# A change to a kernel

A Trainium2 kernel in raw Bass. Each change is traced through the code before it is run; then its result is given, and at the end why.

## The inputs

From the reference program:

~~~python
kernel_name = 'mk_flamingo_gated_d2_seqx_r4_0a4cf0'
~~~

The reference program's inputs, by name, type and shape:

~~~text
x: float32 [2, 1024, 256]
ctx_1024: float32 [2, 77, 256]
mask_BxS2_bf0: bool [2, 77]
g_xattn: float32 [2]
g_ffn: float32 [2]
L0_xattn_Wq: float32 [256, 256]
L0_xattn_bq: float32 [256]
L0_xattn_Wk: float32 [256, 256]
L0_xattn_bk: float32 [256]
L0_xattn_Wv: float32 [256, 256]
L0_xattn_bv: float32 [256]
L0_ffn_w_gate: float32 [768, 256]
L0_ffn_w_up: float32 [768, 256]
L0_ffn_w_down: float32 [256, 768]
L1_xattn_Wq: float32 [256, 256]
L1_xattn_bq: float32 [256]
L1_xattn_Wk: float32 [256, 256]
L1_xattn_bk: float32 [256]
L1_xattn_Wv: float32 [256, 256]
L1_xattn_bv: float32 [256]
L1_xattn_Wo: float32 [256, 256]
L1_xattn_bo: float32 [256]
L1_xattn_logit_scale: float32 [16]
L1_xattn_bias_table: float32 [257, 16]
L1_ffn_w_red: float32 [256, 16]
L1_ffn_wg: float32 [8, 16]
L1_ffn_W1: float32 [8, 256, 512]
L1_ffn_b1: float32 [8, 512]
L1_ffn_W2: float32 [8, 512, 256]
L1_ffn_b2: float32 [8, 256]
~~~

## The kernel

This version passes the check below. Parts that the changes do not touch are left out, as marked.

~~~python
import numpy as np
import concourse.bass as bass
from concourse import mybir
from contextlib import ExitStack
F32 = mybir.dt.float32
BF16 = mybir.dt.bfloat16
I16 = mybir.dt.int16
I32 = mybir.dt.int32
U8 = mybir.dt.uint8
ALU = mybir.AluOpType
ACT = mybir.ActivationFunctionType
AX = mybir.AxisListType
ds = bass.ds
P = 128
NB, S, D = 2, 1024, 256
NT = NB * S // P
TB = S // P
KEYS = 77
CH = D // P
H, HD = 16, 16
HK = H * KEYS
HQ = 4
HQK = HQ * KEYS
NQ = H // HQ
VE = 2 * HD
F = 768
FJ = F // P
BLK = 32
QB = 512
NQB = NB * S // QB
HB = QB // 2
E, HID, G = 8, 512, 16
# ... lines 33 to 38 left out
ROW = D + 2
# ... lines 40 to 50 left out
MX, MG, MZ, MU, MP = 1, 2, 3, 4, 5
CSC, K1, V1S, WRT_, WGT_, GMS = 1, 2, 3, 4, 5, 6
class Signals:
    def __init__(self, sem):
# ... lines 55 to 58 left out
        self.ld_l1 = sem("ld_l1")
# ... lines 60 to 68 left out
        self.pool_consts = sem("pool_consts")
# ... lines 70 to 73 left out
        self.k0_ps = sem("k0_ps")
        self.k0_sb = sem("k0_sb")
        self.a0_ps = sem("a0_ps")
        self.a0_sb = sem("a0_sb")
        self.v0_ps = sem("v0_ps")
        self.v0_sb = sem("v0_sb")
# ... lines 80 to 86 stand in the diff
        self.ext_sb = sem("ext_sb")
        self.wrT_sb = sem("wrT_sb")
        self.wss_sb = sem("wss_sb")
        self.wnorm_sb = sem("wnorm_sb")
        self.wgn_sb = sem("wgn_sb")
        self.wgT_sb = sem("wgT_sb")
        self.gm_sb = sem("gm_sb")
# ... lines 94 to 96 left out
        self.wsteps_sb = sem("wsteps_sb")
        self.wround_sb = sem("wround_sb")
        self.wq_sb = sem("wq_sb")
        self.wT_ps = sem("wT_ps")
        self.wT_sb = sem("wT_sb")
        self.mv_a = sem("mv_a")
# ... lines 103 to 109 stand in the diff
        self.xT_sb = sem("xT_sb")
        self.s0_ps = sem("s0_ps")
        self.nmax_a = sem("nmax_a")
        self.p0 = sem("p0")
        self.pT0_ps = sem("pT0_ps")
        self.pT0_sb = sem("pT0_sb")
        self.o0_ps = sem("o0_ps")
        self.x1_done = sem("x1_done")
        self.mv_b = sem("mv_b")
        self.rstd_b = sem("rstd_b")
        self.y_b = sem("y_b")
        self.y2T_ps = sem("y2T_ps")
# ... lines 122 to 128 stand in the diff
        self.gu_sb = sem("gu_sb")
        self.scal_g = sem("scal_g")
        self.sig_done = sem("sig_done")
        self.z_done = sem("z_done")
# ... lines 133 to 139 stand in the diff
        self.x2_done = sem("x2_done")
        self.mv_c = sem("mv_c")
        self.rstd_c = sem("rstd_c")
        self.y_c = sem("y_c")
        self.y3T_ps = sem("y3T_ps")
        self.y3T_sb = sem("y3T_sb")
# ... lines 146 to 199 left out
        self.act_step = sem("act_step")
# ... lines 201 to 205 left out
        self.eng, self.sem, self.base, self.n = eng, sem, 0, 0
# ... lines 207 to 210 left out
    def link(self, ins):
        self.eng.wait_ge(self.sem, self.mark(ins))
    def enter(self, i, per):
        self.done, self.per = self.base + self.n, per
# ... lines 215 to 218 left out
def flamingo_kernel(nc, a, out):
    ctx = ExitStack()
    with ctx:
        def sb(name, shape, dt=F32):
            return ctx.enter_context(nc.sbuf_tensor(name, shape, dt))
        def sem(name):
            return ctx.enter_context(nc.semaphore(name))
        bank = [ctx.enter_context(nc.psum_tensor(f"bank{i}", [P, 512], F32)) for i in range(8)]
        pb = [b[:, :] for b in bank]
        rows_d = nc.dram_tensor("token_rows", [NT * P, ROW], F32).ap()
        ext_d = nc.dram_tensor("bias_by_distance", [H, EXT], F32).ap()
        X = sb("x_rows", [P, NT, ROW])
        YT = sb("yT", [P, CH, NB * S])
        BIGG = sb("big_g", [P, FJ * NB * S])
        BIGU = sb("big_u", [P, FJ * NB * S])
        TMP = sb("tmp", [P, 6144])
        FW = sb("ffn_w", [P, 4608])
        GT = BIGG[:, :].rearrange("p (j n) -> p j n", j=FJ)
        UT_ = BIGU[:, :].rearrange("p (j n) -> p j n", j=FJ)
# ... lines 238 to 248 left out
        ident = sb("ident", [P, P])
        flipb = sb("flipb", [P, P], BF16)
        ones = sb("ones", [P, P])
        onesb = sb("onesb", [P, P], BF16)
        before = sb("before", [P, P], BF16)
        headof = sb("headof", [P, 8])
        expand = part(BIGU, 10880, [H, D])
        mhalf = sb("mhalf", [P, NT])
        half = sb("half", [E, 1])
        warm = sb("warm", [1, 1])
# ... lines 259 to 300 left out
        WUT = part(FW, 0, [P, CH, F])
        WGT = part(FW, CH * F, [P, CH, F])
        WDT = part(FW, 2 * CH * F, [P, FJ, D])
        WNI = part(BIGU, 0, [P, 48, BLK])
        wamax = sb("wamax", [P, 144])
        wscale = sb("wscale", [P, 144])
        wrec = sb("wrec", [P, 144])
        amY = sb("amY", [P, NT // 4])
        amG = sb("amG", [P, NQB * FJ])
        amU = sb("amU", [P, NQB * FJ])
# ... lines 311 to 316 stand in the diff
        nz = part(TMP, 0, [P, 2, HF], I16)
        nu = part(TMP, HF, [P, 2, HF], I16)
        y3 = part(TMP, 0, [P, 4, D])
        WK1 = part(BIGU, 9280, [P, CH, D])
        WV1 = part(BIGU, 9792, [P, CH, D])
# ... lines 322 to 324 left out
        bk1 = sb("bk1", [P, CH])
        bv1 = part(BIGU, 10304, [1, D])
        bo1 = sb("bo1", [P, D])
        ls = sb("ls", [H, 1])
        els = sb("els", [H, 1])
        hscale = sb("hscale", [H, 1])
        cscale = sb("cscale", [P, CH])
        keep8 = sb("keep8", [P, NB * KEYS], U8)
        keep = part(BIGU, 10560, [P, NB * KEYS])
        K1T = sb("k1T", [P, CH, NB * KEYS])
        KBD = sb("k_blockdiag", [P, NB * CH * 8, KEYS])
        V1 = sb("v1", [KEYS, NB * H, VE])
# ... lines 337 to 354 left out
        WR = part(BIGU, 11136, [P, CH, G])
        WRT = part(BIGU, 11168, [G, D])
        wg = sb("wg", [E, G])
        wg2 = sb("wg2", [E, G])
        wgn = sb("wgn", [E, G])
        wss = sb("wss", [E, 3])
        WGNT = sb("wgnT", [G, E])
        GM = sb("gm", [P, CH, 32])
        W1 = part(BIGG, 0, [P, E * CH, HID])
        W2 = part(BIGU, 0, [P, E * HJ, D])
        B1 = part(FW, 0, [P, E * HID])
# ... lines 366 to 417 left out
        def _(sp):
# ... lines 419 to 431 left out
            for n, g in enumerate(("g_xattn", "g_ffn")):
                sp.dma_start(gates[:, 2 * n:2 * n + 2], row(a[g]).to_broadcast([P, 2])).then_inc(s.ld_l0, 16)
# ... lines 434 to 441 left out
            sp.dma_start(WK1, chunks(a["L1_xattn_Wk"])).then_inc(s.ld_l1, 16)
            sp.dma_start(WV1, chunks(a["L1_xattn_Wv"])).then_inc(s.ld_l1, 16)
            sp.dma_start(WQ1[:, :, :], chunks(a["L1_xattn_Wq"])).then_inc(s.ld_l1, 16)
            sp.dma_start(WO1[:, :, :], chunks(a["L1_xattn_Wo"])).then_inc(s.ld_l1, 16)
            sp.dma_start(bq1[:, :], column(a["L1_xattn_bq"]), allow_slow_non_contiguous=True).then_inc(s.ld_l1, 16)
            sp.dma_start(bk1[:, :], column(a["L1_xattn_bk"]), allow_slow_non_contiguous=True).then_inc(s.ld_l1, 16)
            sp.dma_start(bv1, row(a["L1_xattn_bv"])).then_inc(s.ld_l1, 16)
            sp.dma_start(bo1[:, :], row(a["L1_xattn_bo"]).to_broadcast([P, D])).then_inc(s.ld_l1, 16)
            sp.dma_start(ls[:, :], a["L1_xattn_logit_scale"].rearrange("(h a) -> h a", a=1)).then_inc(s.ld_l1, 16)
            mask = a["mask_BxS2_bf0"].rearrange("b k -> (b k)").rearrange("(a n) -> a n", a=1)
            sp.dma_start(keep8[:, :], mask.to_broadcast([P, NB * KEYS])).then_inc(s.ld_l1, 16)
            sp.dma_start(mrow8[:, :], mask).then_inc(s.ld_l1, 16)
            sp.dma_start(WR, chunks(a["L1_ffn_w_red"])).then_inc(s.ld_l1, 16)
            sp.dma_start(wg[:, :], a["L1_ffn_wg"]).then_inc(s.ld_l1, 16)
            sp.dma_start(tab0[:, :], a["L1_xattn_bias_table"][0:1, :]).then_inc(s.ld_l1, 16)
# ... lines 457 to 465 left out
            sp.wait_ge(s.p_done, 2 + 2 * NQB)
# ... lines 467 to 477 left out
            sp.dma_start(B1, row(a["L1_ffn_b1"].rearrange("e h -> (e h)")).to_broadcast([P, E * HID])).then_inc(s.ld_b1, 16)
            sp.wait_ge(s.x3_done, NT)
            sp.dma_start(B2, row(a["L1_ffn_b2"].rearrange("e h -> (e h)")).to_broadcast([P, E * D])).then_inc(s.ld_b2, 16)
            rows_t = rows_d.rearrange("(t p) c -> p t c", p=P)
            sp.wait_ge(s.ln_row, 1)
            sp.dma_start(rows_t[:, 0:TB, :], X[:, 0:TB, :]).then_inc(s.row_stored0, 16)
            sp.dma_start(rows_t[:, TB + NEAR:NT, :], X[:, TB + NEAR:NT, :]).then_inc(s.row_stored1, 16)
            sp.wait_ge(s.ln_row, 2)
            sp.dma_start(rows_t[:, TB:TB + NEAR, :], X[:, TB:TB + NEAR, :]).then_inc(s.row_stored2, 16)
        @block.gpsimd
        def _(pool):
            c = Chain(pool, s.pool_step)
            c.link(pool.memset(ident[:, :], 0.0))
            c.link(pool.memset(ones[:, :], 1.0))
            c.link(pool.affine_select(out=ident[:, :], in_=ident[:, :], compare_op=ALU.not_equal, fill=1.0,
                                      base=0, pattern=[[-1, P]], channel_multiplier=1))
            pool.tensor_copy(onesb[:, :], ones[:, :])
# ... lines 495 to 497 left out
            pool.memset(half[:, :], 0.5)
            pool.memset(warm[:, :], 0.0)
            pool.memset(GM[:, :, :], 0.0)
            pool.memset(mhalf[:, :], -0.5).then_inc(s.consts, 1)
            c.link(pool.affine_select(out=headof[:, :], in_=ones[:, 0:8], compare_op=ALU.is_ge, fill=0.0,
                                      base=0, pattern=[[-HD, 8]], channel_multiplier=1))
            c.link(pool.affine_select(out=headof[:, :], in_=headof[:, :], compare_op=ALU.is_ge, fill=0.0,
                                      base=HD - 1, pattern=[[HD, 8]], channel_multiplier=-1))
            c.link(pool.memset(expand, 1.0))
            c.link(pool.affine_select(out=expand, in_=expand, compare_op=ALU.is_ge, fill=0.0,
                                      base=0, pattern=[[1, D]], channel_multiplier=-HD))
            c.link(pool.affine_select(out=expand, in_=expand, compare_op=ALU.is_ge, fill=0.0,
                                      base=HD - 1, pattern=[[-1, D]], channel_multiplier=HD))
            c.link(pool.affine_select(out=before[:, :], in_=onesb[:, :], compare_op=ALU.is_gt, fill=0.0,
                                      base=0, pattern=[[1, P]], channel_multiplier=-1))
            c.link(pool.affine_select(out=earlier[:, :, :], in_=ones[:, 0:E * E].rearrange("p (a b) -> p a b", a=E),
# ... lines 514 to 525 left out
            pool.tensor_copy(rank[:, :], rank_i).then_inc(s.pool_consts, 1)
            def rstds(t, mv_ready, done, per):
                pool.wait_ge(mv_ready, t + 4)
                pool.sem_inc(s.pool_past, 1)
                c.link(pool.tensor_scalar(ve[:, :], mv[:, :, 1], EPS, None, ALU.add))
                pool.tensor_tensor(rstd[:, :], ve[:, :], mhalf[:, 0:4], ALU.pow).then_inc(done, 1)
            def rstds_of(a, b, ready, done, n):
                pool.wait_ge(ready, n)
                c.link(pool.tensor_scalar(ve4[:, a:b], mv4[:, a:b, 1], EPS, None, ALU.add))
                pool.tensor_tensor(rstd4[:, a:b], ve4[:, a:b], mhalf[:, a:b], ALU.pow).then_inc(done, 1)
            def quantised(n, part_):
                b = slice(48 * n, 48 * (n + 1))
                if part_ == 0:
                    pool.wait_ge(s.wstep_sb, n + 1)
                    if n:
                        pool.wait_ge(s.wq_sb, n)
                    pool.tensor_tensor(WNI, WN[:, b, :], wrec[:, b].unsqueeze(2).to_broadcast([P, 48, BLK]),
                                       ALU.mult).then_inc(s.wsteps_sb, 1)
                else:
                    pool.wait_ge(s.wround_sb, n + 1)
                    (pool.tensor_tensor(WN[:, b, :], WNI, wscale[:, b].unsqueeze(2).to_broadcast([P, 48, BLK]),
                                              ALU.mult)).then_inc(s.wq_sb, 1)
# ... lines 548 to 550 left out
            rstds_a(1)
            for g in range(NT // 4):
                rstds(4 * g, s.mv_b, s.rstd_b, 2)
                if g < 2:
                    rstds_a(g + 2)
                if g == 0:
# ... lines 557 to 570 stand in the diff
            for b in range(NB):
                pool.tensor_copy(mask16[:, b, :].rearrange("p (h k) -> p h k", h=H),
                                 mrow3[:, b, :].unsqueeze(1).to_broadcast([1, H, KEYS]))
            pool.wait_ge(s.y2T_ps, 2 * NQB)
            for k in range(3):
                f3 = far3[:, k, :].rearrange("p (h k) -> p h k", h=H)
                ins = pool.tensor_copy(f3, tab0[:, :].unsqueeze(2).to_broadcast([1, H, KEYS]))
                if k < 2:
                    c.link(ins)
                    c.link(pool.tensor_tensor(tab0[:, :], tab0[:, :], f3[:, :, 0], ALU.subtract))
            ins.then_inc(s.const_sb, 1)
# ... lines 582 to 593 stand in the diff
                for ci in range(CH):
                    n = (b * CH + ci) * 8
                    last = pool.tensor_tensor(KBD[:, n:n + 8, :],
# ... lines 597 to 602 stand in the diff
            with pool.Fori(0, NT // 4) as i:
                c.enter(i, 1)
                rstds(4 * i, s.mv_c, s.rstd_c, 1)
            c.leave(NT // 4)
            pool.wait_ge(s.wo_sb, 1)
            pool.wait_ge(s.y_c, NT)
            pool.tensor_tensor(X[:, :, 0:D], X[:, :, 0:D], bo1[:, :].unsqueeze(1).to_broadcast([P, NT, D]),
                               ALU.add).then_inc(s.bo_added, 1)
# ... lines 611 to 650 left out
        def _(act):
            c = Chain(act, s.act_step)
            def copy(out_, in_, ready, n, done, **k):
                act.wait_ge(ready, n)
                act.activation(out_, in_, ACT.Copy, **k).then_inc(done, 1)
# ... lines 656 to 659 left out
            copy(CTXT, pb[0][:, 0:2 * NB * KEYS].rearrange("p (c n) -> p c n", c=CH), s.ctxT_ps, 1, s.ctxT_sb)
# ... lines 661 to 664 left out
            copy(A0[:, :, :], pb[3][:, 0:2 * NB * KEYS].rearrange("p (c n) -> p c n", c=CH), s.a0_ps, 1, s.a0_sb)
            copy(R0, pb[3][:, 320:320 + NB * KEYS], s.a0_ps, 1, s.a0_sb)
            copy(V0[:, :, :], pb[4][0:KEYS, :].rearrange("p (b n) -> p b n", b=NB), s.v0_ps, 1, s.v0_sb,
                 scale=tg[0:KEYS, 0:1])
            def xT_out(g):
                for ci in range(CH):
                    copy(xTa[:, ci, :], pb[ci], s.xT_ps, CH * g + ci + 1, s.xT_sb)
            def weights0(g):
                act.wait_ge(s.nmax_a, g + 1)
                for u in range(4):
                    act.activation(pa[:, u, :], s0[:, u, :], ACT.Exp, bias=nmax[:, u:u + 1],
                                   accum_out=den[:, g % 2, u:u + 1]).then_inc(s.p0, 1)
            def weights0T(g):
                copy(pTa.rearrange("k u p -> k (u p)"), pb[3][0:KEYS, :], s.pT0_ps, g + 1, s.pT0_sb)
            def y2T_out(g):
                for ci in range(CH):
                    copy(YT[:, ci, g * QB:(g + 1) * QB], pb[6 + ci], s.y2T_ps, CH * g + ci + 1, s.y2T_sb)
# ... lines 682 to 688 left out
            for g in range(NT // 4):
                weights0T(g)
                if g < NT // 4 - 1:
                    weights0(g + 1)
                if g < NT // 4 - 2:
                    xT_out(g + 2)
                if g == 1:
# ... lines 696 to 709 stand in the diff
            for q in range(NQB):
                if q == 1:
                    rounded(1)
                if q == 2:
# ... lines 714 to 729 stand in the diff
            with act.Fori(0, NQB) as q:
                c.enter(q, 2)
                for h in range(2):
                    act.wait_ge(s.z_done, 2 * q + h + 1)
                    n3 = ng[:, h, :].rearrange("p (j n) -> p j n", j=3)
                    c.link(act.activation(n3, GT[:, 3 * h:3 * h + 3, ds(q * QB, QB)], ACT.Copy,
                                          scale=sc[:, 13:14]))
                    act.activation(sig[:, h, :], ng[:, h, :], ACT.Sigmoid, scale=sc[:, 12:13]).then_inc(s.sig_done, 1)
                    for j in range(3 * h, 3 * h + 3):
                        copy(UT_[:, j, ds(q * QB, QB)], pb[j], s.gu_ps, FJ * (NQB + q) + j + 1, s.gu_sb)
            c.leave(NQB)
            act.wait_ge(s.scal_z, 1)
            with act.Fori(0, NQB) as q:
                for h in range(2):
                    act.wait_ge(s.p_done, 2 * q + h + 1)
                    act.activation(nz[:, h, :].rearrange("p (j n) -> p j n", j=3),
                                   GT[:, 3 * h:3 * h + 3, ds(q * QB, QB)], ACT.Copy, scale=sc[:, 15:16])
                    act.wait_ge(s.scal_u, 1)
                    act.activation(nu[:, h, :].rearrange("p (j n) -> p j n", j=3),
                                   UT_[:, 3 * h:3 * h + 3, ds(q * QB, QB)], ACT.Copy,
                                   scale=sc[:, 17:18]).then_inc(s.nzu_done, 1)
            def ints(q):
                copy(UT_[:, :, ds(q * HB, HB)], GT[:, :, ds(q * HB, HB)], s.tq_p, q + 1, s.no_done, bias=-MAGIC)
# ... lines 753 to 758 left out
            def y3_out(q):
                for u in range(4):
                    o = position(4 * q + u) * P
                    ps = pb[u if q == NQB - 1 else 4 + u]
                    copy(YT[:, :, o:o + P], ps[:, 0:D].rearrange("p (c n) -> p c n", c=CH),
                         s.y3T_ps, 4 + 4 * q + u + 1, s.y3T_sb)
            with act.Fori(0, 2 * NQB) as q:
                ints(q)
            for q in range(NQB):
                if q == NQB - 1:
                    queries(0)
                y3_out(q)
            def weightsT(t, m):
                copy(pT[:, m // NQ, (m % NQ) * 512:(m % NQ + 1) * 512], pb[6 + m % 2][0:KEYS, :],
                     s.pT_ps, NQ * t + m + 1, s.pT_sb)
            def heads_out(t, u):
                copy(oT[:, u, :], pb[u], s.oT_ps, t + u + 1, s.oT_sb)
            def attended(t, u):
                copy(attT[:, u, :], pb[5][:, 0:D], s.attT_ps, t + u + 1, s.attT_sb)
            def pair(t, first=False, last=False):
                for k in range(2 * NQ):
                    if k >= 2:
                        weightsT(t, k - 2)
                    elif not first:
                        weightsT(t - 2, k + 6)
# ... lines 784 to 791 left out
                    act.activation(e4, e4, ACT.Exp).then_inc(s.e_exp, 1)
# ... lines 793 to 799 left out
            for k in range(2):
                weightsT(NT - 2, k + 6)
# ... lines 802 to 815 left out
            act.activation(LX, LX, ACT.Exp).then_inc(s.ex_sb, 1)
# ... lines 817 to 850 left out
        def _(dve):
            c = Chain(dve, s.dve_step)
            def stats(tiles, ready, after=None):
                if after is not None:
                    dve.wait_ge(*after)
                    dve.sem_inc(s.dve_past, 1)
                marks = [c.mark(dve.bn_stats(stat[:, u, :], x)) for u, x in enumerate(tiles)]
                dve.wait_ge(s.dve_step, marks[3])
                dve.sem_inc(s.dve_past, 1)
# ... lines 860 to 863 left out
            def rows(t):
                return X[:, ds(t, 1), 0:D].rearrange("p a d -> p (a d)")
            def moments0(g):
# ... lines 867 to 870 left out
                for u in range(4):
                    c.mark(dve.bn_stats(stat0[:, u, :], X[:, 4 * g + u, 0:D]))
# ... lines 873 to 875 left out
            def scores0(g):
# ... lines 877 to 881 left out
                for u in range(4):
                    c.mark(dve.scalar_tensor_tensor(s0[:, u, :], pb[2][:, u * KEYS:(u + 1) * KEYS],
                                                    rstd4[:, 4 * g + u:4 * g + u + 1], R0[:, b * KEYS:(b + 1) * KEYS],
                                                    ALU.mult, ALU.add))
                dve.wait_ge(s.dve_step, c.base + c.n)
                dve.tensor_reduce(nmax[:, :], s0, AX.X, ALU.max, negate=True).then_inc(s.nmax_a, 1)
            def weight_steps(n):
                b = slice(48 * n, 48 * (n + 1))
                c.link(dve.tensor_reduce(wamax[:, b], WN[:, b, :], AX.X, ALU.max, apply_absolute_value=True))
                c.link(dve.tensor_scalar(wscale[:, b], wamax[:, b], 1.0 / 7.0, TINY, ALU.mult, ALU.max))
                dve.reciprocal(wrec[:, b], wscale[:, b]).then_inc(s.wstep_sb, 1)
            def y2_in(g):
# ... lines 894 to 896 left out
                for u in range(4):
                    normalise(u, y2a[:, u, :], X[:, 4 * g + u, 0:D]).then_inc(s.y_b, 1)
                dve.wait_ge(s.y_b, 4 * g + 4)
                c.mark(dve.tensor_reduce(amY[:, g:g + 1], y2a, AX.XY, ALU.max, apply_absolute_value=True))
            dve.wait_ge(s.wq0T_ps, 1)
            c.link(dve.tensor_reduce(wqm, pb[1].rearrange("p (c n) -> p c n", c=CH), AX.X, ALU.add))
# ... lines 903 to 905 left out
            for ci in range(CH):
                ins = dve.tensor_scalar(K0T[:, ci, :], pb[2][:, ci * NB * KEYS:(ci + 1) * NB * KEYS],
                                        bk0[:, ci:ci + 1], D ** -0.5, ALU.add, ALU.mult)
# ... lines 909 to 913 left out
            for g in range(NT // 4):
# ... lines 915 to 917 left out
                c.link(dve.reciprocal(rden[:, :], den[:, g % 2, :]))
                for u in range(4):
                    x = X[:, 4 * g + u, 0:D]
                    dve.wait_ge(s.o0_ps, 4 * g + (2 if u < 2 else 4))
                    dve.scalar_tensor_tensor(x, pb[4 + u // 2][:, u % 2 * D:(u % 2 + 1) * D], rden[:, u:u + 1], x,
                                             ALU.mult, ALU.add).then_inc(s.x1_done, 1)
# ... lines 924 to 933 stand in the diff
                if unit is None:
                    scalar(k, amax, ALU.mult, 1.0 / QMAX, ALU.max, TINY)
                    c.link(dve.reciprocal(sc[:, k + 1:k + 2], sc[:, k:k + 1]))
                else:
                    scalar(k, amax, ALU.mult, unit)
                    scalar(k, sc[:, k:k + 1], ALU.mult, 1.0 / QMAX, ALU.max, TINY)
# ... lines 940 to 947 stand in the diff
                dve.tensor_scalar(YT[:, :, q * QB:(q + 1) * QB], YT[:, :, q * QB:(q + 1) * QB], sc[:, 11:12], MAGIC,
# ... lines 949 to 960 stand in the diff
                c.enter(q, FJ)
                for j in range(FJ):
                    dve.wait_ge(s.gu_sb, FJ + FJ * q + j + 1)
                    c.mark(dve.tensor_reduce(amG[:, ds(FJ * q + j, 1)], GT[:, j, ds(q * QB, QB)], AX.X, ALU.max,
                                             apply_absolute_value=True))
# ... lines 966 to 988 stand in the diff
                dve.wait_ge(s.sig_done, 2 * q + h + 1)
                return c.mark(dve.tensor_scalar(sig[:, h, :], sig[:, h, :], (U16 - 1) / U16, MAGIC / U16,
                                                ALU.min, ALU.add))
            def gated(q, h, mark):
                dve.wait_ge(s.dve_step, mark)
                dve.scalar_tensor_tensor(GT[:, half(h), ds(q * QB, QB)], sig[:, h, :].rearrange("p (j n) -> p j n", j=3),
                                         MAGIC / U16, ng[:, h, :].rearrange("p (j n) -> p j n", j=3),
                                         ALU.subtract, ALU.mult).then_inc(s.z_done, 1)
            def largest_gated(q, h):
                dve.wait_ge(s.z_done, 2 + 2 * q + h + 1)
                c.mark(dve.tensor_reduce(amZ[:, ds(2 * q + h, 1)], GT[:, half(h), ds(q * QB, QB)], AX.XY, ALU.max,
                                         apply_absolute_value=True))
            def largest_up(q, h):
                for j in range(3 * h, 3 * h + 3):
                    dve.wait_ge(s.gu_sb, FJ + FJ * (NQB + q) + j + 1)
                    c.mark(dve.tensor_reduce(amU[:, ds(FJ * q + j, 1)], UT_[:, j, ds(q * QB, QB)], AX.X, ALU.max,
                                             apply_absolute_value=True))
            with dve.Fori(0, NQB) as q:
                c.enter(q, FJ + 4)
# ... lines 1008 to 1015 left out
            c.leave(NQB)
            dve.wait_ge(s.dve_step, c.base)
            dve.tensor_reduce(sc[:, 4:5], amZ[:, :], AX.X, ALU.max).then_inc(s.am_sb, 1)
            dve.tensor_reduce(sc[:, 6:7], amU[:, :], AX.X, ALU.max).then_inc(s.am_sb, 1)
            dve.wait_ge(s.ar_sb, MZ)
            dve.sem_inc(s.p_done, 2)
            step_of(14, sc[:, 5:6], sc[:, 12:13])
            dve.sem_inc(s.scal_z, 1)
            dve.wait_ge(s.ar_sb, MU)
            step_of(16, sc[:, 7:8], sc[:, 10:11])
            dve.sem_inc(s.scal_u, 1)
            scalar(18, sc[:, 14:15], ALU.mult, sc[:, 16:17])
            with dve.Fori(0, NQB) as q:
                c.enter(q, 2)
                for h in range(2):
                    dve.wait_ge(s.nzu_done, 2 * q + h + 1)
                    dve.tensor_tensor(GT[:, half(h), ds(q * QB, QB)], nz[:, h, :].rearrange("p (j n) -> p j n", j=3),
                                      nu[:, h, :].rearrange("p (j n) -> p j n", j=3), ALU.mult).then_inc(s.p_done, 1)
                for h in range(2):
                    dve.wait_ge(s.p_done, 2 + 2 * q + h + 1)
                    c.mark(dve.tensor_reduce(amP[:, ds(2 * q + h, 1)], GT[:, half(h), ds(q * QB, QB)], AX.XY, ALU.max,
                                             apply_absolute_value=True))
            c.leave(NQB)
            dve.wait_ge(s.dve_step, c.base)
            dve.tensor_reduce(sc[:, 8:9], amP[:, :], AX.X, ALU.max).then_inc(s.am_sb, 1)
            dve.wait_ge(s.ar_sb, MP)
            step_of(19, sc[:, 9:10], sc[:, 18:19])
            with dve.Fori(0, 2 * NQB) as q:
                b = GT[:, :, ds(q * HB, HB)]
                dve.tensor_scalar(b, b, sc[:, 20:21], MAGIC, ALU.mult, ALU.add).then_inc(s.tq_p, 1)
            scalar(21, sc[:, 19:20], ALU.mult, tg[:, 2:3])
            with dve.Fori(0, NT // 4) as i:
                c.enter(i, 4)
                t = 4 * i
                for u in range(4):
                    dve.wait_ge(s.dn_ps, t + u + 1)
                    dve.scalar_tensor_tensor(rows(t + u), pb[u][:, 0:D], sc[:, 21:22], rows(t + u),
                                             ALU.mult, ALU.add).then_inc(s.x2_done, 1)
# ... lines 1054 to 1059 left out
            def head_out(t, u):
                dve.wait_ge(s.o_ps, t + u + 1)
                o = pb[u][:, 0:H * VE].rearrange("p (h d) -> p h d", d=VE)
                c.link(dve.reciprocal(rd[:, u, :], o[:, :, HD]))
                dve.tensor_tensor(att[:, u, :].rearrange("p (h d) -> p h d", d=HD), o[:, :, 0:HD],
                                  rd[:, u, :].unsqueeze(2).to_broadcast([P, H, HD]), ALU.mult).then_inc(s.att_sb, 1)
            def residual(t, tile, u):
                dve.wait_ge(s.wo_ps, t + u + 1)
                dve.tensor_tensor(rows(tile + u), pb[5][:, 0:D], rows(tile + u), ALU.add).then_inc(s.x3_done, 1)
            def moments(t, tile):
                dve.wait_ge(s.x3_done, t + 2)
                dve.sem_inc(s.dve_past, 1)
# ... lines 1072 to 1074 left out
                dve.sem_inc(s.dve_past, 1)
# ... lines 1076 to 1079 left out
            def pair(t, before):
                for k in range(2 * NQ):
# ... lines 1082 to 1093 left out
                    dve.tensor_tensor(e_[:, u, hq * HQK:(hq + 1) * HQK].rearrange("p (h k) -> p h k", h=HQ), s4,
                                      m4.unsqueeze(2).to_broadcast([P, HQ, KEYS]), ALU.subtract).then_inc(s.e_sub, 1)
# ... lines 1096 to 1187 left out
            dve.scalar_tensor_tensor(sid, tok, -float(P), gone, ALU.add, ALU.add).then_inc(s.owner_sb, 1)
# ... lines 1189 to 1192 left out
            def bias1(u, i):
                e = dve.value_load(EXPS[0:1, ds(2 * i + u, 1)], min_val=0, max_val=E - 1)
                dve.wait_ge(s.h_ps, 2 * i + u + 1)
                dve.tensor_tensor(hb[:, u, :], pb[2 + u], B1[:, ds(e * HID, HID)], ALU.add).then_inc(s.hb_sb, 1)
# ... lines 1197 to 1199 left out
            def result(u, i, first=False):
# ... lines 1201 to 1206 left out
                dve.scalar_tensor_tensor(res[:, u, :], ob[:, u, :], coef_s[:, ds(2 * i + u, 1)], row[:, 0:D],
                                         ALU.mult, ALU.add).then_inc(s.res_sb, 1)
# ... lines 1209 to 1215 left out
            dve.sem_inc(s.res_sb, 2)
# ... lines 1217 to 1229 left out
        def _(pe):
            def mm(out_, lhsT, rhs, first, last):
                return pe.matmul(out_, lhsT=lhsT, rhs=rhs, start=first, stop=last)
# ... lines 1233 to 1244 left out
            def keysT(ps, w, done):
                for dj in range(CH):
                    for ci in range(CH):
                        ins = mm(ps[:, dj * NB * KEYS:(dj + 1) * NB * KEYS], w[:, ci, dj * P:(dj + 1) * P],
                                 CTXT[:, ci, :], ci == 0, ci == CH - 1)
                ins.then_inc(done, 1)
            def values(ps, w, bias, done):
                for b in range(NB):
                    for ci in range(CH):
                        mm(ps[0:KEYS, b * D:(b + 1) * D], CTXT[:, ci, b * KEYS:(b + 1) * KEYS], w[:, ci, :], ci == 0, False)
                    ins = mm(ps[0:KEYS, b * D:(b + 1) * D], ones[0:1, 0:KEYS], bias, False, True)
                ins.then_inc(done, 1)
            pe.wait_ge(s.ctxT_sb, 1)
            keysT(pb[2], WK0, s.k0_ps)
            values(pb[4], WV0, bv0, s.v0_ps)
            pe.wait_ge(s.wq0T_sb, CH)
            pe.wait_ge(s.k0_sb, 1)
            for ci in range(CH):
                for dj in range(CH):
                    mm(pb[3][:, ci * NB * KEYS:(ci + 1) * NB * KEYS], WQ0T[:, dj, ci * P:(ci + 1) * P], K0T[:, dj, :],
                       dj == 0, dj == CH - 1)
            for dj in range(CH):
                ins = mm(pb[3][:, 320:320 + NB * KEYS], bq0[:, dj:dj + 1].to_broadcast([P, P]), K0T[:, dj, :],
                         dj == 0, dj == CH - 1)
            ins.then_inc(s.a0_ps, 1)
            def transposed(ps, y, done):
                for ci in range(CH):
                    ins = pe.transpose(ps[:, ci * P:(ci + 1) * P], y[:, ci * P:(ci + 1) * P], ident[:, :])
                ins.then_inc(done, 1)
            def x_in(g):
                if g % 2 == 0:
                    pe.wait_ge((s.ld_x, s.ld_x1)[g // 2], 16)
                if g:
                    pe.wait_ge(s.xT_sb, CH * g)
                for ci in range(CH):
                    for u in range(4):
                        ins = pe.transpose(pb[ci][:, u * P:(u + 1) * P], X[:, 4 * g + u, ci * P:(ci + 1) * P], ident[:, :])
                    ins.then_inc(s.xT_ps, 1)
            def scores0(g):
                sl = slice(4 * g // TB * KEYS, (4 * g // TB + 1) * KEYS)
                pe.wait_ge(s.xT_sb, CH * (g + 1))
                if g:
                    pe.wait_ge(s.nmax_a, g)
                for u in range(4):
                    for ci in range(CH):
                        ins = mm(pb[2][:, u * KEYS:(u + 1) * KEYS], xTa[:, ci, u * P:(u + 1) * P], A0[:, ci, sl],
                                 ci == 0, ci == CH - 1)
                ins.then_inc(s.s0_ps, 1)
            def weights0T(g):
                for u in range(4):
                    pe.wait_ge(s.p0, 4 * g + u + 1)
                    ins = pe.transpose(pb[3][0:KEYS, u * P:(u + 1) * P], pa[:, u, :], ident[:, :])
                ins.then_inc(s.pT0_ps, 1)
            def attended0(g):
                pe.wait_ge(s.pT0_sb, g + 1)
                if g:
                    pe.wait_ge(s.x1_done, 4 * g)
                for u in range(4):
                    mm(pb[4 + u // 2][:, u % 2 * D:(u % 2 + 1) * D], pTa[:, u, :], V0[:, 4 * g // TB, :],
                       True, True).then_inc(s.o0_ps, 1)
            def y2_in(g):
# ... lines 1306 to 1308 left out
                for ci in range(CH):
                    for u in range(4):
                        ins = pe.transpose(pb[6 + ci][:, u * P:(u + 1) * P], y2a[:, u, ci * P:(ci + 1) * P], ident[:, :])
# ... lines 1312 to 1315 left out
            scores0(0)
            x_in(1)
            for g in range(NT // 4):
                weights0T(g)
                if g < NT // 4 - 1:
                    scores0(g + 1)
# ... lines 1322 to 1375 stand in the diff
                    for j in range(FJ):
                        pe.wait_ge(s.gu_sb, FJ * (n * NQB + q) + j + 1)
                        for ci in range(CH):
                            ins = mm(pb[j], w[:, ci, j * P:(j + 1) * P], YT[:, ci, ds(q * QB, QB)], ci == 0, ci == CH - 1)
                        ins.then_inc(s.gu_ps, 1)
            def down(q):
                for u in range(4):
# ... lines 1383 to 1386 left out
                    for j in range(FJ):
                        ins = mm(pb[u][:, 0:D], UT_[:, j, t * P:(t + 1) * P], WDT[:, j, :], j == 0, j == FJ - 1)
                    ins.then_inc(s.dn_ps, 1)
            def queries(t):
                for dj in range(CH):
                    for ci in range(CH):
                        ins = mm(pb[4][:, dj * 2 * P:(dj + 1) * 2 * P], WQ1[:, ci, dj * P:(dj + 1) * P],
                                 YT[:, ci, ds(t * P, 2 * P)], ci == 0, ci == CH - 1)
                ins.then_inc(s.q_ps, 2)
            def y3_in(q):
                for u in range(4):
# ... lines 1398 to 1400 left out
                    transposed(pb[u if q == NQB - 1 else 4 + u], y3[:, u, :], s.y3T_ps)
            pe.wait_ge(s.gu_sb, FJ + 2 * FJ * NQB)
            pe.sem_inc(s.y3T_ps, 4)
            for q in range(NQB):
# ... lines 1405 to 1407 left out
            pe.wait_ge(s.y3T_sb, 4 * NQB - 7)
            queries(0)
            y3_in(NQB - 1)
            def scores(b, k, near):
                u, hq = k // NQ, k % NQ
                ps = pb[2 + k % 2][:, 0:HQK]
                cols = slice(hq * HQK, (hq + 1) * HQK)
                ci, n = hq // 2, (b * CH + hq // 2) * 8 + (hq % 2) * HQ
                mm(ps, qT[:, ci, u * P:(u + 1) * P], KBD[:, n:n + HQ, :].rearrange("p h k -> p (h k)"), True, False)
                if near:
                    for m in range(3):
                        mm(ps, flipb[:, :], BN[:, 3 * u + m, cols], False, False)
                ins = mm(ps, onesb[0:1 if near else 4, :], CM[0:1 if near else 4, b, cols], False, True)
                ins.then_inc(s.s_ps, 1)
            def weightsT(t, k):
                u, hq = k // NQ, k % NQ
                pe.wait_ge(s.e_exp, NQ * t + k + 1)
                for h in range(HQ):
                    ins = pe.transpose(pb[6 + k % 2][0:KEYS, h * P:(h + 1) * P],
                                       e_[:, u, hq * HQK + h * KEYS:hq * HQK + (h + 1) * KEYS], ident[:, :])
                ins.then_inc(s.pT_ps, 1)
            def heads(b, t, k):
                u, hq = k // NQ, k % NQ
                pe.wait_ge(s.pT_sb, NQ * t + k + 1)
                for g in range(HQ):
                    h = hq * HQ + g
                    ins = mm(pb[u][g * VE:(g + 1) * VE, hq * P:(hq + 1) * P], V1[:, b * H + h, :],
# ... lines 1435 to 1437 left out
            def tokens_back(t, u):
                pe.wait_ge(s.oT_sb, t + u + 1)
                for hq in range(NQ):
                    ins = pe.transpose(pb[u][:, hq * P:(hq + 1) * P], oT[:, u, hq * P:(hq + 1) * P], ident[:, :])
# ... lines 1442 to 1445 left out
            def project(t, u):
                pe.wait_ge(s.attT_sb, t + u + 1)
                for ci in range(CH):
                    ins = mm(pb[5][:, 0:D], attT[:, u, ci * P:(ci + 1) * P], WO1[:, ci, :], ci == 0, ci == CH - 1)
# ... lines 1450 to 1506 left out
            def logits_back(g):
                pe.wait_ge(s.lT_sb, g + 1)
                pe.transpose(pb[6][:, g * P:(g + 1) * P], lT[:, g % 2, :], ident[:, :]).then_inc(s.lg_ps, 1)
# ... lines 1510 to 1595 left out
~~~

## The check

Each version is built for the chip and then run in the instruction-level simulator with its race detector on. The run must end, and the outputs must be finite and agree with the reference within bounds. A version can fail by a data race, a semaphore race, a deadlock, NaN or inf, wrong values, a read of memory that it has not written, or a refusal by the build. The simulator fills memory that was never written with NaN and refuses most reads of bytes that still belong to an earlier tile.

## Change 1, to the kernel above

~~~diff
--- before.py
+++ after.py
@@ -80,7 +80,6 @@
         self.els_sb = sem("els_sb")
         self.hsc_sb = sem("hsc_sb")
         self.l1_ps = sem("l1_ps")
-        self.csc_sb = sem("csc_sb")
         self.k1_sb = sem("k1_sb")
         self.v1_sb = sem("v1_sb")
         self.kbd_sb = sem("kbd_sb")
@@ -103,7 +102,8 @@
         self.rstd_a = sem("rstd_a")
         self.keep_sb = sem("keep_sb")
         self.slots_sb = sem("slots_sb")
-        self.wn_sb = sem("wn_sb")
+        self.wdT_ps = sem("wdT_ps")
+        self.wdT_sb = sem("wdT_sb")
         self.scal_u = sem("scal_u")
         self.wqm_sb = sem("wqm_sb")
         self.xT_ps = sem("xT_ps")
@@ -122,7 +122,6 @@
         self.y2T_sb = sem("y2T_sb")
         self.am_sb = sem("am_sb")
         self.ar_sb = sem("ar_sb")
-        self.scal_x = sem("scal_x")
         self.tq_y = sem("tq_y")
         self.nq = sem("nq")
         self.gu_ps = sem("gu_ps")
@@ -133,7 +132,6 @@
         self.scal_z = sem("scal_z")
         self.nzu_done = sem("nzu_done")
         self.p_done = sem("p_done")
-        self.scal_p = sem("scal_p")
         self.tq_p = sem("tq_p")
         self.no_done = sem("no_done")
         self.dn_ps = sem("dn_ps")
@@ -311,6 +309,7 @@
         amZ = sb("amZ", [P, 2 * NQB])
         amP = sb("amP", [P, 2 * NQB])
         sc = sb("scalars", [P, 32])
+        diag = sb("diag", [P, P])
         HF = 3 * QB
         ng = part(TMP, 0, [P, 2, HF], I16)
         sig = part(TMP, 2 * HF, [P, 2, HF])
@@ -557,14 +556,15 @@
                     quantised(0, 0)
                 if g == 1:
                     quantised(0, 1)
-            pool.wait_ge(s.ld_l1, 16 * 14)
-            pool.tensor_scalar(keep, keep8[:, :], -1.0, 1.0, ALU.mult, ALU.add).then_inc(s.keep_sb, 1)
+                    pool.wait_ge(s.ld_l1, 16 * 14)
+                    pool.tensor_scalar(keep, keep8[:, :], -1.0, 1.0, ALU.mult, ALU.add).then_inc(s.keep_sb, 1)
+                    pool.wait_ge(s.wss_sb, 1)
+                    pool.tensor_tensor(wss[:, 1:2], wss[:, 0:1], half[:, :], ALU.pow).then_inc(s.wnorm_sb, 1)
             def all_max(n):
                 pool.wait_ge(s.am_sb, n)
                 k = 2 * (n - 1)
                 pool.partition_all_reduce(sc[:, k + 1:k + 2], sc[:, k:k + 1], P,
                                           bass.bass_isa.ReduceOp.max).then_inc(s.ar_sb, 1)
-            all_max(MX)
             quantised(1, 0)
             c.link(pool.tensor_scalar(mrow, mrow8[:, :], NEG, None, ALU.mult))
             mrow3 = mrow.rearrange("p (b k) -> p b k", b=NB)
@@ -582,12 +582,9 @@
             pool.wait_ge(s.ld_ext, 16)
             c.link(pool.tensor_copy(ext[:, 0:MAXD - 1], tabT[:, 0:1].to_broadcast([H, MAXD - 1])))
             pool.tensor_copy(ext[:, MAXD - 1:EXT], tabT[:, 0:EXT - MAXD + 1]).then_inc(s.ext_sb, 1)
-            pool.wait_ge(s.wss_sb, 1)
-            pool.tensor_tensor(wss[:, 1:2], wss[:, 0:1], half[:, :], ALU.pow).then_inc(s.wnorm_sb, 1)
             quantised(1, 1)
             quantised(2, 0)
             quantised(2, 1)
-            all_max(MG)
             pool.wait_ge(s.k1_sb, 1)
             K1B = K1T[:, :, :].rearrange("p c (b k) -> p c b k", b=NB)
             for b in range(NB):
@@ -597,6 +594,7 @@
                                               K1B[:, ci, b, :].unsqueeze(1).to_broadcast([P, 8, KEYS]),
                                               headof[:, :].unsqueeze(2).to_broadcast([P, 8, KEYS]), ALU.mult)
             last.then_inc(s.kbd_sb, 1)
+            all_max(MG)
             all_max(MZ)
             all_max(MU)
             all_max(MP)
@@ -696,14 +694,20 @@
                     rounded(0)
                 if g:
                     y2T_out(g - 1)
-            act.wait_ge(s.ld_l1, 16 * 14)
-            act.activation(els[:, :], ls[:, :], ACT.Exp).then_inc(s.els_sb, 1)
+                if g == 0:
+                    act.wait_ge(s.ld_l1, 16 * 14)
+                    act.activation(els[:, :], ls[:, :], ACT.Exp).then_inc(s.els_sb, 1)
+                if g == NT // 4 - 1:
+                    copy(V1[:, :, 0:HD], pb[1][0:KEYS, :].rearrange("p (n d) -> p n d", d=HD), s.l1_ps, V1S, s.v1_sb)
+                    copy(WRT, pb[2][0:G, 0:D], s.l1_ps, WRT_, s.wrT_sb)
             for g in range(3):
-                copy(FW[:, (3 + g) * 512:(4 + g) * 512], pb[g], s.wT_ps, g + 1, s.wT_sb)
+                copy(FW[:, (3 + g) * 512:(4 + g) * 512], pb[3 + g], s.wT_ps, g + 1, s.wT_sb)
+            copy(WGNT[:, :], pb[2][0:G, D:D + E], s.l1_ps, WGT_, s.wgT_sb)
+            copy(GM[:, :, 0:E], pb[2][:, 2 * D - CH * E:2 * D].rearrange("p (c e) -> p c e", c=CH), s.l1_ps, GMS, s.gm_sb)
             y2T_out(NT // 4 - 1)
+            act.sem_inc(s.gu_sb, FJ)
             for q in range(NQB):
                 copy(YT[:, :, q * QB:(q + 1) * QB], YT[:, :, q * QB:(q + 1) * QB], s.tq_y, q + 1, s.nq, bias=-MAGIC)
-            act.sem_inc(s.gu_sb, FJ)
             act.wait_ge(s.pool_consts, 1)
             def gate_out(q, j):
                 copy(GT[:, j, q * QB:(q + 1) * QB], pb[j], s.gu_ps, FJ * q + j + 1, s.gu_sb)
@@ -714,16 +718,13 @@
                     rounded(2)
                 if q == 2:
                     act.wait_ge(s.wq_sb, 3)
+                if q == 3:
+                    act.activation(warm[:, :], warm[:, :], ACT.Sigmoid)
                 for j in range(FJ):
                     gate_out(q, j)
-            for g in range(6):
-                w = g if g < 3 else g + 3
-                copy(FW[:, w * 512:(w + 1) * 512], pb[(2, 3, 4)[g % 3]], s.wT_ps, 3 + g + 1, s.wT_sb)
-            copy(V1[:, :, 0:HD], pb[7][0:KEYS, :].rearrange("p (n d) -> p n d", d=HD), s.l1_ps, V1S, s.v1_sb)
-            copy(WRT, pb[0][0:G, 0:D], s.l1_ps, WRT_, s.wrT_sb)
-            copy(WGNT[:, :], pb[0][0:G, D:D + E], s.l1_ps, WGT_, s.wgT_sb)
-            copy(GM[:, :, 0:E], pb[1][:, 0:CH * E].rearrange("p (c e) -> p c e", c=CH), s.l1_ps, GMS, s.gm_sb)
-            act.activation(warm[:, :], warm[:, :], ACT.Sigmoid)
+            for g in range(3):
+                copy(FW[:, g * 512:(g + 1) * 512], pb[(6, 7, 0)[g]], s.wT_ps, 3 + g + 1, s.wT_sb)
+            act.wait_ge(s.wdT_ps, 3)
             act.wait_ge(s.ld_const, 16 * 7)
             act.wait_ge(s.ext_stored, 16)
             act.wait_ge(s.scal_g, 1)
@@ -924,10 +925,32 @@
                 stats([X[:, 4 * g + u, 0:D] for u in range(4)], s.mv_b, (s.x1_done, 4 * g + 4))
                 if g < 2:
                     moments0(g + 2)
+                if g == 2:
+                    dve.wait_ge(s.wnorm_sb, 1)
+                    c.link(dve.tensor_scalar(wss[:, 1:2], wss[:, 1:2], 1e-4, None, ALU.max))
+                    c.link(dve.reciprocal(wss[:, 2:3], wss[:, 1:2]))
+                    dve.tensor_scalar(wgn[:, :], wg[:, :], wss[:, 2:3], None, ALU.mult).then_inc(s.wgn_sb, 1)
+                    dve.memset(V1[:, :, HD:HD + 1], 1.0)
+                    dve.memset(V1[:, :, HD + 1:VE], 0.0)
+                if g == 3:
+                    dve.wait_ge(s.l1_ps, K1)
+                    c.link(dve.tensor_copy(cscale[:, :], pb[0][:, 0:CH]))
+                    dve.wait_ge(s.keep_sb, 1)
+                    for ci in range(CH):
+                        o = CH + ci * NB * KEYS
+                        c.link(dve.tensor_scalar(K1T[:, ci, :], pb[0][:, o:o + NB * KEYS],
+                                                 bk1[:, ci:ci + 1], cscale[:, ci:ci + 1], ALU.add, ALU.mult))
+                    dve.tensor_tensor(K1T[:, :, :], K1T[:, :, :], keep.unsqueeze(1).to_broadcast([P, CH, NB * KEYS]),
+                                      ALU.mult).then_inc(s.k1_sb, 1)
                 y2_in(g)
                 if g == 0:
                     dve.wait_ge(s.ld_ffn, 16 * 3)
                     weight_steps(0)
+                if g == 1:
+                    dve.wait_ge(s.els_sb, 1)
+                    dve.tensor_scalar(hscale[:, :], els[:, :], 4.0, HD ** -0.5, ALU.min, ALU.mult).then_inc(s.hsc_sb, 1)
+                    c.link(dve.tensor_tensor(wg2[:, :], wg[:, :], wg[:, :], ALU.mult))
+                    dve.tensor_reduce(wss[:, 0:1], wg2[:, :], AX.X, ALU.add).then_inc(s.wss_sb, 1)
             def scalar(k, in_, op0, s1, op1=None, s2=None):
                 c.link(dve.tensor_scalar(sc[:, k:k + 1], in_, s1, s2, op0, op1 if op1 is not None else ALU.bypass))
             def step_of(k, amax, unit):
@@ -940,8 +963,10 @@
                     c.link(dve.reciprocal(sc[:, k + 1:k + 2], sc[:, k:k + 1]))
                     scalar(k + 1, sc[:, k + 1:k + 2], ALU.mult, unit)
             dve.wait_ge(s.dve_step, c.base + c.n)
-            dve.tensor_reduce(sc[:, 0:1], amY[:, :], AX.X, ALU.max).then_inc(s.am_sb, 1)
+            c.link(dve.tensor_reduce(sc[:, 0:1], amY[:, :], AX.X, ALU.max))
+            dve.tensor_scalar(diag[:, :], ident[:, :], sc[:, 0:1], None, ALU.mult).then_inc(s.am_sb, 1)
             dve.wait_ge(s.ar_sb, MX)
+            c.link(dve.tensor_reduce(sc[:, 1:2], pb[0][:, 0:P], AX.X, ALU.max))
             step_of(10, sc[:, 1:2], None)
             dve.wait_ge(s.y2T_sb, CH * NQB)
             for q in range(NQB):
@@ -949,12 +974,6 @@
                                   ALU.mult, ALU.add).then_inc(s.tq_y, 1)
             weight_steps(1)
             weight_steps(2)
-            dve.wait_ge(s.els_sb, 1)
-            dve.tensor_scalar(hscale[:, :], els[:, :], 4.0, HD ** -0.5, ALU.min, ALU.mult).then_inc(s.hsc_sb, 1)
-            c.link(dve.tensor_tensor(wg2[:, :], wg[:, :], wg[:, :], ALU.mult))
-            dve.tensor_reduce(wss[:, 0:1], wg2[:, :], AX.X, ALU.add).then_inc(s.wss_sb, 1)
-            dve.memset(V1[:, :, HD:HD + 1], 1.0)
-            dve.memset(V1[:, :, HD + 1:VE], 0.0)
             c.link(dve.tensor_scalar(WO1[:, :, :], WO1[:, :, :], tg[:, 1:2], None, ALU.mult))
             dve.tensor_scalar(bo1[:, :], bo1[:, :], tg[:, 1:2], None, ALU.mult).then_inc(s.wo_sb, 1)
             with dve.Fori(0, NQB) as q:
@@ -966,23 +985,13 @@
             c.leave(NQB)
             dve.wait_ge(s.dve_step, c.base)
             dve.tensor_reduce(sc[:, 2:3], amG[:, :], AX.X, ALU.max).then_inc(s.am_sb, 1)
-            dve.wait_ge(s.l1_ps, CSC)
-            c.link(dve.tensor_copy(cscale[:, :], pb[5][:, 0:CH]))
-            dve.wait_ge(s.l1_ps, K1)
-            dve.wait_ge(s.keep_sb, 1)
-            for ci in range(CH):
-                c.link(dve.tensor_scalar(K1T[:, ci, :], pb[6][:, ci * NB * KEYS:(ci + 1) * NB * KEYS],
-                                         bk1[:, ci:ci + 1], cscale[:, ci:ci + 1], ALU.add, ALU.mult))
-            dve.tensor_tensor(K1T[:, :, :], K1T[:, :, :], keep.unsqueeze(1).to_broadcast([P, CH, NB * KEYS]),
-                              ALU.mult).then_inc(s.k1_sb, 1)
-            dve.wait_ge(s.wnorm_sb, 1)
-            c.link(dve.tensor_scalar(wss[:, 1:2], wss[:, 1:2], 1e-4, None, ALU.max))
-            c.link(dve.reciprocal(wss[:, 2:3], wss[:, 1:2]))
-            dve.tensor_scalar(wgn[:, :], wg[:, :], wss[:, 2:3], None, ALU.mult).then_inc(s.wgn_sb, 1)
             dve.wait_ge(s.ar_sb, MG)
             step_of(12, sc[:, 3:4], sc[:, 10:11])
             dve.sem_inc(s.z_done, 2)
             dve.sem_inc(s.scal_g, 1)
+            for g in range(3):
+                dve.wait_ge(s.wdT_ps, g + 1)
+                dve.tensor_copy(FW[:, (6 + g) * 512:(7 + g) * 512], pb[3 + g]).then_inc(s.wdT_sb, 1)
             def half(h):
                 return slice(3 * h, 3 * h + 3)
             def rounded(q, h):
@@ -1322,54 +1331,59 @@
                 attended0(g)
                 if g < NT // 4 - 2:
                     x_in(g + 2)
+                if g == 2:
+                    pe.wait_ge(s.ld_l1, 16 * 14)
+                    pe.wait_ge(s.pool_consts, 1)
+                    pe.wait_ge(s.hsc_sb, 1)
+                    pe.wait_ge(s.xT_sb, CH * NT // 4)
+                    for ci in range(CH):
+                        ins = mm(pb[0][:, ci:ci + 1], expand[:, ci * P:(ci + 1) * P], hscale[:, :], True, True)
+                    ins.then_inc(s.l1_ps, 1)
+                    keysT(pb[0][:, CH:CH + 2 * NB * KEYS], WK1, s.l1_ps)
+                    values(pb[1], WV1, bv1, s.l1_ps)
+                if g == 3:
+                    for ci in range(CH):
+                        ins = pe.transpose(pb[2][0:G, ci * P:(ci + 1) * P], WR[:, ci, :], ident[:, :])
+                    ins.then_inc(s.l1_ps, 1)
                 if g:
                     y2_in(g - 1)
             WF = TMP[:, 0:4608]
             src = [1536 + j * D + ci * P for ci in range(CH) for j in range(FJ)]
             src += [j * D + ci * P for ci in range(CH) for j in range(FJ)]
             src += [3072 + o * F + j * P for j in range(FJ) for o in range(CH)]
-            def weightsT(w, ps):
+            def weightsT(w, ps, done):
                 for k in range(4):
                     ins = pe.transpose(ps[:, k * P:(k + 1) * P], WF[:, src[4 * w + k]:src[4 * w + k] + P], ident[:, :])
-                ins.then_inc(s.wT_ps, 1)
+                ins.then_inc(done, 1)
             pe.wait_ge(s.wq_sb, 1)
-            pe.wait_ge(s.xT_sb, CH * NT // 4)
+            pe.wait_ge(s.x1_done, NT)
             for g in range(3):
-                weightsT(3 + g, pb[g])
+                weightsT(3 + g, pb[3 + g], s.wT_ps)
+            pe.wait_ge(s.wgn_sb, 1)
+            pe.wait_ge(s.wrT_sb, 1)
+            pe.transpose(pb[2][0:G, D:D + E], wgn[:, :], ident[0:E, 0:E]).then_inc(s.l1_ps, 1)
+            pe.wait_ge(s.wgT_sb, 1)
+            for ci in range(CH):
+                o = 2 * D - (CH - ci) * E
+                ins = mm(pb[2][:, o:o + E], WRT[:, ci * P:(ci + 1) * P], WGNT[:, :], True, True)
+            ins.then_inc(s.l1_ps, 1)
             y2_in(NT // 4 - 1)
+            pe.wait_ge(s.am_sb, MX)
+            mm(pb[0][:, 0:P], ones[:, :], diag[:, :], True, True).then_inc(s.ar_sb, 1)
             pe.wait_ge(s.wT_sb, 3)
+            pe.wait_ge(s.gm_sb, 1)
             pe.wait_ge(s.y2T_sb, CH * NQB)
-            def layer1_operands():
-                pe.wait_ge(s.gu_sb, FJ + FJ * NQB)
-                pe.wait_ge(s.wq_sb, 3)
-                for g in range(6):
-                    if g >= 3:
-                        pe.wait_ge(s.wT_sb, 3 + g - 2)
-                    weightsT(g if g < 3 else g + 3, pb[(2, 3, 4)[g % 3]])
-                pe.wait_ge(s.ld_l1, 16 * 14)
-                pe.wait_ge(s.pool_consts, 1)
-                pe.wait_ge(s.hsc_sb, 1)
-                for ci in range(CH):
-                    ins = mm(pb[5][:, ci:ci + 1], expand[:, ci * P:(ci + 1) * P], hscale[:, :], True, True)
-                ins.then_inc(s.l1_ps, 1)
-                keysT(pb[6], WK1, s.l1_ps)
-                values(pb[7], WV1, bv1, s.l1_ps)
-                for ci in range(CH):
-                    ins = pe.transpose(pb[0][0:G, ci * P:(ci + 1) * P], WR[:, ci, :], ident[:, :])
-                ins.then_inc(s.l1_ps, 1)
-                pe.wait_ge(s.wgn_sb, 1)
-                pe.wait_ge(s.wrT_sb, 1)
-                pe.transpose(pb[0][0:G, D:D + E], wgn[:, :], ident[0:E, 0:E]).then_inc(s.l1_ps, 1)
-                pe.wait_ge(s.wgT_sb, 1)
-                for ci in range(CH):
-                    ins = mm(pb[1][:, ci * E:(ci + 1) * E], WRT[:, ci * P:(ci + 1) * P], WGNT[:, :], True, True)
-                ins.then_inc(s.l1_ps, 1)
-                pe.wait_ge(s.gm_sb, 1)
-                pe.wait_ge(s.k1_sb, 1)
-                pe.wait_ge(s.wT_sb, 9)
             for n, w in enumerate((WGT, WUT)):
                 if n:
-                    layer1_operands()
+                    pe.wait_ge(s.wq_sb, 3)
+                    pe.wait_ge(s.gu_sb, FJ + FJ * NQB - FJ + 1)
+                    for g in range(3):
+                        weightsT(g, pb[(6, 7, 0)[g]], s.wT_ps)
+                    pe.wait_ge(s.gu_sb, FJ + FJ * NQB)
+                    for g in range(3):
+                        weightsT(6 + g, pb[3 + g], s.wdT_ps)
+                    pe.wait_ge(s.wT_sb, 6)
+                    pe.wait_ge(s.wdT_sb, 3)
                 with pe.Fori(0, NQB) as q:
                     if n == 0:
                         pe.wait_ge(s.nq, q + 1)
~~~

### Trace

1. Hunks in order.
 - Signals: `csc_sb`, `wn_sb`, `scal_x`, `scal_p` go; `wdT_ps`, `wdT_sb` come.
 - SBUF: new `diag` [P,128] F32, 512 bytes per partition.
 - Pool: `keep` and the `wss` pow move to g == 1; `all_max(MX)` goes; `all_max(MG)` moves behind the KBD products.
 - ACT: `els` at g == 0; V1 and WRT copies at g == 3 from banks 1 and 2; gate weights from banks 3-5; WGNT and GM from bank 2; `sem_inc(gu_sb, FJ)` earlier; three up-weight copies from banks 6, 7, 0; a wait on `wdT_ps` 3.
 - DVE: hscale/wss at g == 1, wgn/V1 memsets at g == 2, cscale/K1T at g == 3 from bank 0; `diag`; the maximum read from bank 0; three copies of the down weights from banks 3-5.
 - PE: layer-1 operands at g == 2 and g == 3, GM before `y2_in(3)`, the ones-by-diag matmul, weight transposes split around the end of the gate phase.

2. Numbers: NT//4 = 4, CH = 2, FJ = 6, NQB = 4. `l1_ps` gets 1 (cscale), 2 (`keysT`), 3 (`values`), 4 (WR), 5 (wgn), 6 (GM), all on PE in that order. These match K1 = 2, V1S = 3, WRT_ = 4, WGT_ = 5, GMS = 6. DVE reads cscale under K1, later than value 1. The count agrees.

3. Does the startup ring close into a deadlock?
 - g = 0: ACT does `xT_out(2)`, then waits for `ld_l1`, which comes from DMAs, and raises `els_sb`. Whether SP has a wait ahead of those loads is in lines left out.
 - g = 1: PE issues `x_in(3)` after `xT_sb` 6, which `xT_out(2)` gave. Pool does `rstds(4)`, `rstds_a(3)`, then `quantised(0, 1)` on `wround_sb` 1 from ACT `rounded(0)`. ACT needs only PE and DVE work of trip 1 for it. DVE ends trip 1 with `els_sb`, hscale, `wss_sb`; its `rstd_b` came from Pool before Pool's `wss_sb` wait. Pool then raises `wnorm_sb`.
 - g = 2: DVE adds x1 and takes statistics before waiting on `wnorm_sb`. PE waits for `hsc_sb` 1 (DVE trip 1) and `xT_sb` 8 (ACT trip 1). DVE trip 1 needs at most `y2_in(0)`, which PE issued in trip 1.
 - g = 3: DVE waits `l1_ps` 2 from PE trip 2 and `keep_sb` from Pool trip 1. PE issues WR, then `y2_in(2)`; ACT does `y2T_out(2)`, V1, WRT. Every arrow points backwards, so no cycle.

4. Banks 0 and 1 at g == 2. PE writes bank 0 columns 0:2 and 2:310, bank 1 rows 0:77. Their last users are the `xT_out` copies, all eight counted by `xT_sb` 8. The groups in bank 0 follow one another, each finished before the next start. By the Trainium skill's PSUM page, a `first_mm` clears bits and leaves data, so cscale survives `keysT`. DVE reads bank 0 only at `l1_ps` 2, when PE has moved to bank 1. Closed by `dve.wait_ge(s.l1_ps, K1)`.

5. Bank 2 at g == 3: could DVE still be reading scores? `weights0T(3)` waits `p0` 13 to 16, and ACT raises those after `nmax_a` 4. DVE raises that after the scores are read. So WR at 0:256 is safe. The wgn transpose waits `wrT_sb` and writes 256:264; GM waits `wgT_sb` and writes 496:504 and 504:512. ACT reads 496:512. Reads and writes of bank 2 alternate under semaphores, and `gm_sb` precedes the gate matmuls.

6. Are operands ready? `expand` was written before `pool_consts`, which PE waits for. WR, WK1, WV1, bv1 are under `ld_l1` 224. `bk1` and `wg` reach DVE through ACT's `ld_l1` wait and `els_sb`. GM was memset by Pool before `consts`; ACT now copies into it ahead of its own `pool_consts` wait, but `l1_ps` 6 follows PE's wait on `pool_consts`, so the order holds. BIGU parts: WK1 9280-9792, WV1 to 10304, bv1 to 10560, keep 10560-10868, expand 10880-11136, WR to 11168, WRT to 11424: disjoint. Other parts of BIGU stand in lines left out.

7. Banks 3-5 for gate weights: `pT0_sb` 4 frees bank 3, `x1_done` 16 frees 4 and 5. PE's transposes use `pb[3 + g]`, ACT copies the same banks to FW blocks 3-5. On ACT the three copies come before WGNT, on PE the three transposes come before wgn. `wgn_sb` was raised in DVE trip 2. No inversion.

8. MX path. DVE links the amY reduce, then writes `diag` and raises `am_sb` to 1. ones^T times diag gives row m, column j = sc0[j]; the reduce over 128 columns gives each partition the overall maximum. Shapes are 128 by 128, fp32, and output lies in bank 0, whose K1T reads DVE finished before. The `ar_sb` increment is PE's first; Pool's next one needs `am_sb` 2, which DVE raises after seeing `ar_sb` 1. So a wait on MX can be met by PE's increment only, and the later levels are Pool's. Bank 0 is rewritten by the gate after `nq` 1, which follows `step_of(10, ...)` and `tq_y`.

9. Earlier `sem_inc(s.gu_sb, FJ)`: a sequencer increment may fire before ACT copies end. Does it release a bank early? PE also waits `wT_sb` 3, `gm_sb` 1, `y2T_sb` 8 and `nq`. Bank 1's V1 copy precedes these on ACT, whose queue the Trainium skill's tensor-engine page calls strict FIFO. Closed.

10. End of gate phase. PE waits `gu_sb` 6 + 24 - 6 + 1 = 25, which is trip q = 3, j = 0: bank 0 copied out. Banks 6 and 7 were freed by `y2T_sb` 8. ACT takes `wT_ps` 4, 5, 6 from banks 6, 7, 0 into FW 0:1536, not read by the gate. At `gu_sb` 30 PE writes banks 3-5 with blocks 6-8; DVE copies them to 3072:4608, which is WDT. PE then waits `wT_sb` 6 and `wdT_sb` 3, so bank 0 and banks 3-5 are free for up.

11. Can DVE fail to reach those copies? It waits `ar_sb` 2. Pool reaches `all_max(MG)` after `quantised(2, 1)` (its `wround_sb` 3 is raised on ACT no later than trip q = 2) and after KBD, with `k1_sb` long raised. PE is not needed beyond gate. No deadlock.

12. TMP reuse: ACT writes ng at TMP 0 while PE transposes WF from TMP? `act.wait_ge(s.wdT_ps, 3)` closes it. UT_ overwrites `keep` and `mrow` candidates after Pool's `all_max(MG)` chain through `scal_g`. V1's memset columns 16:32 and ACT's 0:16 are disjoint.

13. Removed signals have no printed user left; users in lines left out, and any other wait on `wT_sb` 9, cannot be read. `diag` adds only 512 bytes, and the total cannot be formed.

14. No fault was found. The riskiest access is PE's reuse of bank 0, carrying K1T input, the maximum, the gate, then an up-weight transpose. `pe.wait_ge(s.am_sb, MX)`, `nq`, and `gu_sb` 25 close it in turn. Remaining doubt rests on aliases and waits in lines left out. The forecast is a pass.

Verdict before the run: it passes the check (chance of passing: 85 in 100).

### Result

The version passed the check. It also gave the right result on a Trainium2 chip.

## Why change 1 passed

A near version failed with a data race:

~~~text
RaceCondition: Single-core race (core 0)
WRITE(tmp) without proper synchronization with prior op READ(tmp) which is PE instruction #243, but this WRITE is only synchronized with PE instructions through #242.
Prior Instruction I-3331 :  PE Matmult wait:S[gu_sb]>=30 out=[dt.float32@bank3_set:[[512, 128], [1, 128]]] in=[dt.float32@ident_set:[[128, 128], [1, 128]], dt.float32@tmp_set+3072:[[6144, 128], [1, 128]]] start_tensor_calc=True stop_tensor_calc=True is_transpose=True tile_size=(128, 128) tile_position=(0, 0) 
[cut]
~~~

From that version to this one:

~~~diff
--- before.py
+++ after.py
@@ -725,4 +725,5 @@
             for g in range(3):
                 copy(FW[:, g * 512:(g + 1) * 512], pb[(6, 7, 0)[g]], s.wT_ps, 3 + g + 1, s.wT_sb)
+            act.wait_ge(s.wdT_ps, 3)
             act.wait_ge(s.ld_const, 16 * 7)
             act.wait_ge(s.ext_stored, 16)
~~~

The easiest place to break is the late read of TMP. `weightsT(6 + g, pb[3 + g], s.wdT_ps)` still reads WF columns 3072:4608 after `gu_sb` 30. `sig = part(TMP, 2 * HF, [P, 2, HF])` covers 3072:6144, so ACT's first Sigmoid output lands at 3072:4608. ACT's other gate, `scal_g`, does not cover those reads: DVE raises it before its own waits on `wdT_ps`, and the chain behind it (`am_sb`, `ar_sb`) needs the gate results, not the down-weight transposes. The `wT_ps` 6 copies order ACT only behind the up-weight transposes.

The near version lacked `act.wait_ge(s.wdT_ps, 3)`. Its message names I-3331, PE #243: a transpose waiting `gu_sb` 30, reading tmp+3072 into bank 3, the first transpose of block 6. The write was ordered only through #242, likely the last transpose of block 2, seen through `wT_ps`. The message does not name the writer; likely it is the Sigmoid into `sig`.

With the wait, all three increments of `wdT_ps` precede ACT's writes. The Trainium skill's tensor-engine page has matmuls complete in program order, so the third covers all twelve transposes. The deciding rule, that a write over bytes another engine reads needs proper synchronization with that read, comes from the message. The chip result was also correct.

The trace in hindsight. The forecast was right. Step 12 decided it, with the right line but the wrong pair. False is "ACT writes ng at TMP 0 while PE transposes WF": `ng` fills TMP 0:1536 and held the gate sources, transposed long before, while the late reads are at 3072:4608, under `sig`. Step 14 then ranked bank 0 as the riskiest access. Step 6 is false in "keep 10560-10868": NB * KEYS is 154, so it ends at 10714; still disjoint. Steps 3, 6 and 13 leaned on left-out lines: SP waits, other BIGU parts, users of removed signals. The pass settles those doubts for this build.

To carry over. When part of a staged weight's transposes is moved later, compare the exact columns still being read with every alias of that buffer, and check that the next writer waits on the last moved read and not only on an earlier batch or a scalar signal.
